# A change to a kernel

A Trainium2 kernel in raw Bass. Each change is traced through the code before it is run; then its result is given, and at the end why.

## The inputs

The reference program's inputs, by name, type and shape:

~~~text
L0_attn_x: float32 [8, 2048, 512]
L0_attn_log_A: float32 [512, 64]
L0_attn_B_param: float32 [512, 64]
L0_attn_C: float32 [512, 64]
L0_attn_D: float32 [512]
L0_ffn_ln_g: float32 [512]
L0_ffn_ln_b: float32 [512]
L0_ffn_w_qkv_l: float32 [512, 1536]
L0_ffn_w_out_l: float32 [512, 512]
L0_ffn_null_q: float32 [512]
L0_ffn_rt_q: float32 [1, 512]
L0_ffn_rt_kv: float32 [1, 512]
L0_ffn_rms_g: float32 [512]
L0_ffn_w_q_h: float32 [512, 512]
L0_ffn_w_kv_h: float32 [512, 8, 128]
L0_ffn_null_kv: float32 [2, 8, 64]
L0_ffn_w_out_h: float32 [512, 512]
~~~

## The kernel

This version passes the check below. Parts that the changes do not touch are left out, as marked.

~~~python
from contextlib import ExitStack
import numpy as np
import concourse.bass as bass
import concourse.mybir as mybir
F32 = mybir.dt.float32
I32 = mybir.dt.int32
U32 = mybir.dt.uint32
BF16 = mybir.dt.bfloat16
F32R = mybir.dt.float32r
ALU = mybir.AluOpType
ACT = mybir.ActivationFunctionType
AX_X = mybir.AxisListType.X
AX_XY = mybir.AxisListType.XY
P = 128
BATCH, SEQ, DIM, STATE = 8, 2048, 512, 64
HEADS, DH = 8, 64
HDH = HEADS * DH
QKV = 3 * HDH
WIN = 64
PAIRS = HEADS // 2
CHUNK = P
NCH = SEQ // CHUNK
TILES = BATCH * NCH
KC = DIM // P
# ... lines 25 to 27 left out
NQ, NKV = 512, 1024
# ... lines 29 to 35 left out
def open_tensors(nc, ctx, dtype=F32):
    def sb(name, shape, dt=dtype):
        return ctx.enter_context(nc.sbuf_tensor(name, shape, dt))
    def ps(name, shape, dt=dtype):
        return ctx.enter_context(nc.psum_tensor(name, shape, dt))
    def sem(name):
        return ctx.enter_context(nc.semaphore(name))
    return sb, ps, sem
def spread(ap, *dims):
    return bass.AP(tensor=ap.tensor, offset=ap.offset, ap=[list(ap.ap[0])] + [list(d) for d in dims])
# ... lines 46 to 59 left out
def prepare_phase(nc, x, log_A, B_param, C, D, keep, kpad, first_group, cb_wide, new_sem, spent):
# ... lines 61 to 63 left out
    with ExitStack() as ctx:
        sb, ps, _ = open_tensors(nc, ctx)
# ... lines 66 to 72 left out
        raw = sb("raw", [P, 3, 2, P])
# ... lines 74 to 101 left out
        with nc.Block() as block:
            @block.sync
            def _(sp):
                for n, a in enumerate((log_A, B_param, C)):
                    rows = a.rearrange("(h p two) n -> p h (two n)", p=P, two=2)
# ... lines 107 to 119 left out
            def _(pool):
# ... lines 121 to 129 left out
            def _(pe):
# ... lines 131 to 146 left out
            def _(act):
# ... lines 148 to 165 left out
            def _(v):
# ... lines 167 to 210 left out
    step(nc.vector.scalar_tensor_tensor(out=mean[:, :], in0=sums[:, :, 1], scalar=float(rest), in1=sums[:, :, 0],
                                        op0=ALU.mult, op1=ALU.add))
# ... lines 213 to 216 left out
    step(nc.vector.scalar_tensor_tensor(out=tmp[:, :], in0=sums[:, :, 1], scalar=float(rest), in1=sums[:, :, 0],
                                        op0=ALU.mult, op1=ALU.add))
    step(nc.vector.tensor_reduce(tmp2[:, :], bn[:, :, :, 2::3], AX_XY, ALU.add))
    step(nc.vector.scalar_tensor_tensor(out=tmp[:, :], in0=tmp[:, :], scalar=P / 2, in1=tmp2[:, :],
                                        op0=ALU.mult, op1=ALU.add))
# ... lines 222 to 228 left out
def conv_homes(sb):
    cols = NCH * BATCH
# ... lines 231 to 244 left out
def conv_phase(nc, x, keep, kpad, x2, homes, xg, first_in, x2_out, load_weights, new_sem, spent):
# ... lines 246 to 248 left out
    with ExitStack() as ctx:
        sb, ps, _ = open_tensors(nc, ctx)
# ... lines 251 to 275 left out
        with nc.Block() as block:
            @block.sync
            def _(sp):
# ... lines 279 to 301 left out
            def _(v):
                HALF = SUB // 2
                def normalise(g, sub, it, par, h):
                    src = xg[g % 2][:, :, :, columns(sub * SUB + h * HALF, HALF)].rearrange("p c b d -> p b c d")
                    dst = xn[par][:, h * HALF:(h + 1) * HALF, :]
# ... lines 307 to 375 left out
            def _(act):
# ... lines 377 to 413 left out
            def _(pool):
# ... lines 415 to 429 left out
            def _(pe):
# ... lines 431 to 451 left out
                def make_y(it, par):
                    pe.wait_ge(toep_made, it + 1)
                    pe.wait_ge(scanned, it + 1)
                    for h in range(2):
# ... lines 456 to 462 left out
                        for i in range(4):
                            for f in pair:
                                q, mine = f % 2 * 4 + i, slice(f // 2 * STATE, (f // 2 + 1) * STATE)
# ... lines 466 to 481 left out
def light_weights_phase(nc, raws, raw_in, w, x2, last_group, x2_out, spent):
    with ExitStack() as ctx:
        sb, ps, sem = open_tensors(nc, ctx)
        g_col, b_col, null_row, raw_rt, raw, raw_o = raws
# ... lines 486 to 497 left out
        with nc.Block() as block:
            @block.gpsimd
            def _(pool):
# ... lines 501 to 503 left out
            def _(sp):
# ... lines 505 to 509 left out
            def _(pe):
# ... lines 511 to 522 left out
            def _(v):
                v.wait_ge(raw_in, RAWS_IN)
                nc.vector.tensor_scalar(g_q[:, :], g_col[:, :], DH ** -0.5, None, ALU.mult).then_inc(dve, 1)
# ... lines 526 to 540 left out
                nc.vector.tensor_tensor(w["out_lo"][:, :, :], raw_o[:, :, :], w["out_hi"][:, :, :].bitcast(F32),
                                        ALU.subtract).then_inc(dve, 1)
                nc.vector.tensor_reduce(rt_mean[:, :], raw_rt, AX_X, ALU.add).then_inc(dve, 1)
                v.wait_ge(dve, RT_SUM)
                nc.vector.tensor_scalar(rt_mean[:, :], rt_mean[:, :], 1.0 / DIM, None, ALU.mult).then_inc(dve, 1)
# ... lines 546 to 553 left out
            def _(act):
# ... lines 555 to 561 left out
                nc.scalar.activation(w["out_hi"][:, :, :], raw_o[:, :, :], ACT.Identity).then_inc(hi_made, 1)
ROUTES = 2
NULL_COLS = 72
ROWS = ROUTES * BATCH
QB, KVB = NQ // P, NKV // P
RING = 8
GT = 4
FIRST = 8
LOOK = 5
STAT_AT = ((0, 1), (2,), (3, 4), (5,))
SLOTS = 6
PER_SEQ = NCH // GT * SLOTS
BIG_BIT = 30
GROUP = GT * P
def product(nc, out, left, right, first=True, last=True):
    (lh, ll), (rh, rl) = left, right
    nc.tensor.matmul(out, lh, rh, start=first, stop=False)
    nc.tensor.matmul(out, lh, rl, start=False, stop=False)
    return nc.tensor.matmul(out, ll, rh, start=False, stop=last)
# ... lines 581 to 592 left out
def light_phase(nc, x2, out, w, keep, s_all, cut, ahead, tables):
# ... lines 594 to 596 left out
    with ExitStack() as ctx:
        sb, ps, sem = open_tensors(nc, ctx)
# ... lines 599 to 618 left out
        xt_hi = sb("l_xt_hi", [P, KC, RING * P], F32R)
        xt_lo = sb("l_xt_lo", [P, KC, RING * P], F32R)
# ... lines 621 to 634 left out
        ps_s = ps("l_ps_s", [P, 2, PAIRS, 2 * P])
# ... lines 636 to 665 left out
        SIDE, MAIN, BOTH = slice(0, WIN), slice(WIN, WIN + P), slice(0, WIN + P)
        def key_runs(j, win):
            at, end = j % RING * P, RING * P
# ... lines 669 to 706 left out
        def rounds(g, j, b):
            if not isinstance(g, int):
                first = j // 2 * 3 + j % 2 * 2
# ... lines 710 to 726 left out
        with nc.Block() as block:
            @block.sync
            def _(sp):
# ... lines 730 to 737 left out
                for slot in range(SLOTS):
                    sp.dma_start(ahead[:, slot, :], x2_t[FIRST + slot]).then_inc(ahead_in[slot], 16)
                sp.wait_ge(x_normed, 1)
                sp.dma_start(xin[:, 0, :], x2_t[2]).then_inc(x_in[0], 16)
                def body(g, j, live, b, routing=False):
# ... lines 743 to 757 left out
                    if not routing:
                        for slot, k in tiles_ahead(j, b):
# ... lines 760 to 762 left out
                            sp.dma_start(ahead[:, slot, :], x2_t[b * PER_SEQ + (FIRST + k + SLOTS)]).then_inc(ahead_in[slot], 16)
# ... lines 764 to 767 left out
            def _(pe):
# ... lines 769 to 776 left out
                def unit(bank, what, made):
                    kind, n, group = what
                    tokens = slice(group % 2 * GROUP, (group % 2 + 1) * GROUP)
                    for k in range(KC):
                        if kind == "v":
                            mine = slice(tokens.start + n * P, tokens.start + (n + 1) * P)
# ... lines 783 to 799 left out
                def scores(j):
                    t = (j - 7) % NCH
                    for pair in range(PAIRS):
                        for h, win in ((0, 0), (1, 1), (0, 1), (1, 0)):
                            rows = slice(h * DH, (h + 1) * DH)
# ... lines 805 to 818 left out
                def turn_side(j):
                    for n in range(HEADS):
                        side, cols = prob[j % 2][:, n // PAIRS, n % PAIRS, SIDE], slice(n * WIN, (n + 1) * WIN)
# ... lines 822 to 835 left out
                pe.wait_ge(zeroed, ZEROED)
# ... lines 837 to 875 left out
                    nc.tensor.matmul(ps_d[:, 0:COLS], tables["before"], tables["equal_c"], start=True, stop=True)
# ... lines 877 to 882 left out
                    nc.tensor.matmul(ps_d[:, 0:COLS], tables["before"], tables["chosen"], start=True, stop=True)
# ... lines 884 to 961 left out
            def _(act):
# ... lines 963 to 967 left out
                def keep_xt(g, j):
                    wait(act, xt_made, g + 1)
                    nc.scalar.activation(xt_hi[:, :, j % RING * P:(j % RING + 1) * P],
                                         ps_c[:, :].rearrange("p (k t) -> p k t", k=KC), ACT.Identity).then_inc(xt_hi_kept, 1)
# ... lines 972 to 974 left out
                def keep_unit(bank, what, kept):
                    if what[0] == "v":
                        nc.scalar.activation(unit_target(what), bank[:, :], ACT.Identity).then_inc(kept, 1)
# ... lines 978 to 980 left out
                act.wait_ge(zeroed, ZEROED)
# ... lines 982 to 1009 left out
                def body(g, j, live, b, routing=False):
# ... lines 1011 to 1029 left out
                    if live(9):
                        wait(act, o_made, g - 8)
                        nc.scalar.activation(at_hi[:, :, :].rearrange("p k t -> p (k t)"), ps_d[:, :],
                                             ACT.Identity).then_inc(o_hi_kept, 1)
                    if live(7):
                        exps(g, (j - 7) % NCH, 0)
                    if live(8):
                        wait(act, main1_made, g - 7)
                        nc.scalar.activation(pt_main[:, 1, :, :].rearrange("p a q -> p (a q)"), ps_a[:, :],
                                             ACT.Identity).then_inc(main1_kept, 1)
# ... lines 1040 to 1049 left out
            def _(v):
                nc.vector.memset(wall[:, :], -1e30).then_inc(zeroed, 1)
                nc.vector.memset(dots[:, :, :].rearrange("p r n -> p (r n)"), 0.0).then_inc(zeroed, 1)
                nc.vector.memset(pt_side[:, :, :, :].rearrange("p h a q -> p (h a q)"), 0.0).then_inc(zeroed, 1)
                nc.vector.memset(val_side[:, :, :].rearrange("p r n -> p (r n)"), 0.0).then_inc(zeroed, 1)
                v.wait_ge(zeroed, ZEROED)
                def keep_xt_lo(g, j):
                    mine = slice(j % RING * P, (j % RING + 1) * P)
                    wait(v, xt_hi_kept, g + 1)
                    nc.vector.tensor_tensor(xt_lo[:, :, mine], ps_c[:, :].rearrange("p (k t) -> p k t", k=KC),
                                            xt_hi[:, :, mine].bitcast(F32), ALU.subtract).then_inc(xt_kept, 1)
                def keep_unit(bank, what, kept):
                    if what[0] == "v":
                        nc.vector.tensor_copy(unit_target(what), bank[:, :]).then_inc(kept, 1)
# ... lines 1064 to 1074 left out
                def squares(first, n, halves, at):
                    step, mean = stat_chain(at), keep["mean2"][:, columns(first, n)]
                    dev, var, square = dev_var[:, 0, 0:n], dev_var[:, 1, 0:n], square_all[:, :, 0:n]
                    wait(v, bn_made, first + n)
# ... lines 1079 to 1117 left out
                def look_ahead(j, b, which):
                    for slot, k in tiles_ahead(j, b)[which:which + 1]:
                        wait(v, ahead_in[slot], b * (16 * NCH // GT) + 16 * (j // GT + 2))
                        nc.vector.bn_stats(bn[:, j // GT % 2, slot, :], ahead[:, slot, :]).then_inc(bn_made, 1)
                        routing_dots(ahead[:, slot, :], dots_before(j, b, k), [dots[:, r, k:k + 1] for r in range(ROUTES)])
                        if k == PER_SEQ - 1:
                            first = b * PER_SEQ + FIRST
# ... lines 1125 to 1131 left out
                def step(ins, at=None):
# ... lines 1133 to 1135 left out
                    v.wait_ge(r_step, r_steps if at is None else at + r_steps)
# ... lines 1137 to 1167 left out
                def between():
                    groups = LOOK * NCH // GT
                    first = TILES - SLOTS
# ... lines 1171 to 1205 left out
                def add_tiles_before():
                    place, count, offset = (tables[n] for n in ("place", "count", "offset"))
# ... lines 1208 to 1306 left out
                def body(g, j, live, b, routing=False):
# ... lines 1308 to 1335 left out
                    if live(9):
                        wait(v, o_hi_kept, g - 8)
                        nc.vector.tensor_tensor(at_lo[:, :, :].rearrange("p k t -> p (k t)"), ps_d[:, :],
                                                at_hi[:, :, :].bitcast(F32).rearrange("p k t -> p (k t)"),
                                                ALU.subtract).then_inc(o_kept, 1)
# ... lines 1341 to 1370 left out
            def _(pool):
# ... lines 1372 to 1379 left out
                pool.wait_ge(zeroed, ZEROED)
                def body(g, j, live, b, routing=False):
# ... lines 1382 to 1389 left out
                    if live(7):
                        t = (j - 7) % NCH
                        wait(pool, inv_made, g - 6)
                        for h in range(2):
                            mine = prob[t % 2][:, h, :, :]
# ... lines 1395 to 1407 left out
                steps(pool, body, make_tables)
def heavy_weights(nc, ctx, rms_g, w_q, w_kv, null_kv, w_out, null_q, w):
    sb, _, sem = open_tensors(nc, ctx)
# ... lines 1411 to 1417 stand in the diff
        sem(f"hw_{n}") for n in ("loaded", "null_in", "zeroed", "g_q", "hi", "lo", "null_hi"))
    LOADS, NULLS = 3, 5
    def parts(k):
        return ((w["q_hi"][:, k, :], w["q_lo"][:, k, :], raw_q[:, k, :], g_q),
                (by_head(w["k_hi"], k), by_head(w["k_lo"], k), raw_kv[:, k, :, 0, :], g_col),
# ... lines 1423 to 1430 stand in the diff
        sp.dma_start(raw_q[:, :, :], w_q.rearrange("(k p) n -> p k n", p=P)).then_inc(loaded, 16)
        sp.dma_start(raw_kv[:, :, :, :, :].rearrange("p k h w d -> p k (h w d)"),
                     w_kv.rearrange("(k p) h n -> p k (h n)", p=P)).then_inc(loaded, 16)
        sp.dma_start(w["out"][:, :, :], w_out.rearrange("(k p) n -> p k n", p=P)).then_inc(null_in, 16)
        for half in range(2):
            sp.dma_start(raw_null[half * DH:(half + 1) * DH, :], null_kv[0].rearrange("h d -> d h"),
                         allow_slow_non_contiguous=True).then_inc(null_in, 16)
        for row, src in ((w["null_v"][:, :], null_kv[1]), (w["null_row"][:, :], null_q)):
# ... lines 1439 to 1451 stand in the diff
            nc.scalar.activation(g_q[:, :], g_col[:, :], ACT.Identity, scale=DH ** -0.5).then_inc(g_q_made, 1)
            act.wait_ge(g_q_made, 1)
        for hi, _, raw, scale in parts(k):
            last = nc.scalar.activation(hi, raw, ACT.Identity, scale=scale[:, k:k + 1])
# ... lines 1456 to 1464 stand in the diff
            last = nc.vector.scalar_tensor_tensor(out=lo, in0=raw, scalar=scale[:, k:k + 1], in1=hi.bitcast(F32),
                                                  op0=ALU.mult, op1=ALU.subtract)
        return last
    return on_sync, on_gpsimd, on_scalar, nulls_on_scalar, on_vector
def routing_phase(nc, tables, keep, lists, weights):
    HI = max(QB, KVB)
    with ExitStack() as ctx:
        sb, ps, sem = open_tensors(nc, ctx)
# ... lines 1473 to 1487 left out
        with nc.Block() as block:
            @block.sync
            def _(sp):
                load_weights(sp)
            @block.gpsimd
            def _(pool):
# ... lines 1494 to 1497 left out
            def _(pe):
# ... lines 1499 to 1508 left out
            def _(act):
                nc.scalar.activation(column_b[:, :], column, ACT.Identity).then_inc(wide_made, 1)
                nc.scalar.activation(steps_wide[:, :, :], spread(steps[:, 0:P], [1, P], [0, NCH]), ACT.Identity).then_inc(wide_made, 1)
                for row in range(ROWS):
# ... lines 1513 to 1515 left out
                    nc.scalar.activation(listed[:, row, :, :].rearrange("p w h -> p (w h)"),
                                         ps_list[row % 4][:, 0:PARTS * HI], ACT.Identity).then_inc(list_kept, 1)
                round_nulls(act)
            @block.vector
            def _(v):
# ... lines 1521 to 1547 left out
                for n, name in enumerate(("factor", "mean", "scale")):
# ... lines 1549 to 1554 left out
def heavy_phase(nc, x2, out, w, keep, lists, shared, val):
    out_rows = out.rearrange("b n d -> (b n) d")
    x2_rows = x2.rearrange("b n d -> (b n) d")
    GROUPS = 1 + NKV // (GT * P)
# ... lines 1559 to 1564 stand in the diff
    HALF = KT // 2
    with ExitStack() as ctx:
        sb, ps, sem = open_tensors(nc, ctx)
        rows_in = [sb(f"h_rows{i}", [P, DIM]) for i in range(SLOTS)]
        at_prob = nc.sbuf_base
        prob = [sb(f"h_prob{i}", [P, NKV]) for i in range(2)]
        at_probs_t = nc.sbuf_base
        probs_t = [sb(f"h_probs_t{i}", [P, KT, P]) for i in range(4)]
# ... lines 1573 to 1581 stand in the diff
        total = sb("h_total", [P, 2, HEADS])
        null_gap = sb("h_null_gap", [P, 2, HEADS])
        null_exp = sb("h_null_exp", [P, 2, HEADS])
        inv = sb("h_inv", [P, 2, HEADS])
        att = sb("h_att", [P, HEADS, DH])
        inv_wide = sb("h_inv_wide", [P, HDH])
        att_sum = sb("h_att_sum", [P, KC * P])
        att_t = sb("h_att_t", [P, KC * P])
        res = [sb("h_res", [P, DIM]), shared]
        ps_s = [ps(f"h_ps_s{i}", [P, 2, 512]) for i in range(2)]
        ps_t = [ps(f"h_ps_t{i}", [P, KT // 2, P]) for i in range(2)]
        ps_o = ps("h_ps_o", [P, KC * P])
        ps_x = ps("h_ps_x", [P, 512])
        gathered = [sem(f"h_gathered{i}") for i in range(SLOTS)]
        res_out = [sem(f"h_res_out{i}") for i in range(2)]
        doubled = [sem(f"h_doubled{a}") for a in range(PAIRS)]
        (normed, xt_turned, xt_hi_kept, xt_kept, projected, hi_kept, lo_kept, v_kept, null_made,
         null_rows_kept, null_rows_turned, null_kept, s_made, max_step, max_made, exp_made, pt_made, pt_kept_dve, pt_kept_act, attended, gap_made,
         null_exp_made, null_part_made, null_turned, null_t_kept, inv_step, inv_wide_made, inv_turned, o_read, att_kept, out_made, res_made) = (
             sem("h_" + n) for n in (
                 "normed xt_turned xt_hi_kept xt_kept projected hi_kept lo_kept v_kept null_made "
                 "null_rows_kept null_rows_turned null_kept s_made max_step max_made exp_made pt_made pt_kept_dve pt_kept_act attended gap_made "
# ... lines 1604 to 1610 left out
        def entry(name, b, n):
            at = b * KVB + n if n < QB else (b + BATCH) * KVB + n - QB
            flat = lists[name][:, :, :].rearrange("p r h -> p (r h)")
            return flat[:, columns(at, 1)]
        def bank(m):
            return ps_s[m % 4 // 2][:, m % 2, :]
        def rows_bank(n):
            at = bank(n) if n < GT else (ps_t[0], ps_t[1], ps_o, ps_x)[n % GT]
            return at if n < GT else at[:, :] if n % GT >= 2 else at[:, :, :].rearrange("p a k -> p (a k)")
        with nc.Block() as block:
            @block.sync
            def _(sp):
                with sp.Fori(0, BATCH) as b:
                    for a in range(PAIRS):
# ... lines 1625 to 1633 stand in the diff
                    out=out_rows, out_offset=bass.IndirectOffsetOnAxis(ap=entry("token", t // QB, t % QB), axis=0),
                    in_=res[t % 2][:, :], in_offset=None, compute_op=ALU.add).then_inc(res_out[t % 2], 16)
            @block.gpsimd
            def _(pool):
                def gather(n):
                    if n >= SLOTS:
                        pool.wait_ge(xt_turned, n - SLOTS + 1)
                    b, t = n // ROWT, n % ROWT
                    nc.gpsimd.indirect_dma_start(
                        out=rows_in[n % SLOTS][:, :], out_offset=None, in_=x2_rows,
                        in_offset=bass.IndirectOffsetOnAxis(ap=entry("token", b, t), axis=0)).then_inc(gathered[n % SLOTS], 16)
                for n in range(SLOTS):
                    gather(n)
                for b in range(BATCH):
                    for n in range(b * ROWT + SLOTS, min((b + 1) * ROWT + SLOTS, BATCH * ROWT)):
                        gather(n)
                    for qt in range(QB):
# ... lines 1651 to 1658 left out
                        nc.gpsimd.tensor_copy(inv_wide[:, :].rearrange("p (h d) -> p h d", h=HEADS),
                                              spread(inv[:, qt % 2, :], [1, HEADS], [0, DH])).then_inc(inv_wide_made, 1)
# ... lines 1661 to 1666 left out
            def _(pe):
                def turn_rows(b, n):
                    pe.wait_ge(normed, b * ROWT + n + 1)
# ... lines 1670 to 1675 left out
                    if n >= 2 * GT:
                        pe.wait_ge(xt_kept, b * ROWT + n - GT + 1)
                    if n == 2 * GT + 3:
                        pe.wait_ge(null_kept, b + 1)
                    for k in range(KC):
                        last = nc.tensor.transpose(rows_bank(n)[:, k * P:(k + 1) * P],
# ... lines 1682 to 1690 stand in the diff
                    for k in range(KC):
                        cols = slice(t * P, (t + 1) * P)
                        last = product(nc, bank(t), (xt_hi[g % 2][:, k, cols], xt_lo[g % 2][:, k, cols]),
# ... lines 1694 to 1705 stand in the diff
                    for qt in range(QB):
                        last = nc.tensor.transpose(ps_x[:, qt * HEADS:(qt + 1) * HEADS], null_rows[:, qt * P:(qt + 1) * P],
                                                   ident[0:HEADS, 0:HEADS])
                    last.then_inc(null_rows_turned, 1)
                def scores(b, i):
                    qt, h = i // HEADS, i % HEADS
                    if i < 2:
# ... lines 1713 to 1723 stand in the diff
                    for half in range(2):
                        if i >= 1:
                            pe.wait_ge((pt_kept_dve, pt_kept_act)[half], b * STEPS + i)
                        for n in range(KT // 2):
                            at = (half * (KT // 2) + n) * P
                            last = nc.tensor.transpose(ps_t[half][:, n, :], prob[i % 2][:, at:at + P], ident[:, :])
                        last.then_inc(pt_made, 1)
                def attend(b, pair, half):
                    qt, k = pair // PAIRS, pair % PAIRS
                    pe.wait_ge((pt_kept_dve, pt_kept_act)[half], b * STEPS + 2 * pair + 2)
                    if k == 0 and half == 0:
                        wait(pe, o_read, b * QB + qt)
                    for n in range(half * HALF, (half + 1) * HALF):
                        for odd in range(2):
# ... lines 1738 to 1761 left out
                def sequence(b, before, after):
                    pe.wait_ge(xt_kept, b * ROWT + GT)
                    for a in range(PAIRS):
# ... lines 1765 to 1769 left out
                        project_t(b, 0, a, w["q_hi"], w["q_lo"], a)
                    for g in range(1, GROUPS):
                        pe.wait_ge(xt_kept, b * ROWT + (g + 1) * GT)
                        for a in range(PAIRS):
                            if g == 1:
                                pe.wait_ge(lo_kept, b * ROWT + a + 1)
                            else:
                                pe.wait_ge(v_kept, b * KT + (g - 2) * GT + a + 1)
                            project_t(b, g, g * 8 - 4 + a, w["k_hi"], w["k_lo"], a)
                        if g == 1:
                            null_scores(b)
                        for t in range(GT):
                            if t == 2 and g + 1 < GROUPS:
                                for n in range((g + 1) * GT, (g + 2) * GT):
                                    turn_rows(b, n)
                            if t == 3 and g + 1 == GROUPS:
                                scores(b, 0)
                            pe.wait_ge(lo_kept, b * ROWT + g * GT + t + 1)
                            project_v(b, g, t)
                            if t == 0 and g == 1:
                                turn_null_rows(b)
                    scores(b, 1)
                    for i in range(STEPS + 2):
                        if i < STEPS:
                            turn_probs(b, i)
# ... lines 1795 to 1801 left out
                        if i >= 3 and i % 2 == 1:
                            for half in range(2):
                                attend(b, (i - 2) // 2, half)
# ... lines 1805 to 1813 left out
            def _(act):
                def keep_rows(b, n):
                    act.wait_ge(xt_turned, b * ROWT + n + 1)
# ... lines 1817 to 1819 left out
                        act.wait_ge(projected, b * 20 + 4)
                    nc.scalar.activation(xt_hi[n // GT % 2][:, :, n % GT * P:(n % GT + 1) * P],
                                         rows_bank(n).rearrange("p (k t) -> p k t", k=KC), ACT.Identity).then_inc(xt_hi_kept, 1)
                def keep_null(b, qt):
# ... lines 1824 to 1835 stand in the diff
                    if i >= 2:
                        act.wait_ge(pt_made, 2 * (b * STEPS + i) - 2)
                    nc.scalar.activation(prob[i % 2][:, :].rearrange("p (a k) -> p a k", a=2), ps_s[i % 2][:, :, :], ACT.Exp,
                                         bias=neg_max[:, qt % 2, h:h + 1],
                                         accum_out=total[:, qt % 2, h:h + 1]).then_inc(exp_made, 1)
                nc.scalar.preload_act_table_set("natural_log_exp_and_others")
                def sequence(b, before, after):
                    for a in range(PAIRS):
# ... lines 1844 to 1853 stand in the diff
                                    keep_rows(b, n)
                            if t == 3 and g + 1 == GROUPS:
                                exponential(b, 0)
                            act.wait_ge(projected, b * 20 + g * 8 + t + 1)
                            nc.scalar.activation(val[:, (g - 1) * GT + t, :], bank(t), ACT.Identity,
                                                 scale=entry("factor", b, g * GT + t)).then_inc(v_kept, 1)
                    for i in range(STEPS):
# ... lines 1861 to 1865 left out
                        nc.scalar.activation(probs_t[i % 4][:, HALF:, :], ps_t[1][:, :, :],
                                             ACT.Identity).then_inc(pt_kept_act, 1)
# ... lines 1868 to 1881 left out
            def _(v):
                def normalise(b, n):
                    slot = n % SLOTS
                    v.wait_ge(gathered[slot], (b * (ROWT // SLOTS) + n // SLOTS + 1) * 16)
                    nc.vector.tensor_scalar(rows_in[slot][:, :], rows_in[slot][:, :], entry("mean", b, n), entry("scale", b, n),
                                            ALU.subtract, ALU.mult).then_inc(normed, 1)
                def keep_rows_lo(b, n):
                    v.wait_ge(xt_hi_kept, b * ROWT + n + 1)
                    at = slice(n % GT * P, (n % GT + 1) * P)
                    nc.vector.tensor_tensor(xt_lo[n // GT % 2][:, :, at], rows_bank(n).rearrange("p (k t) -> p k t", k=KC),
# ... lines 1892 to 1908 stand in the diff
                    v.wait_ge(s_made, b * STEPS + i + 1)
                    nc.vector.tensor_reduce(at, ps_s[i % 2][:, :, :].rearrange("p a k -> p (a k)"), AX_X, ALU.max,
                                            negate=True).then_inc(max_step, 1)
                    v.wait_ge(max_step, b * STEPS + i + 1)
                    nc.vector.tensor_tensor(at, at, neg_null[:, qt, h:h + 1], ALU.min).then_inc(max_made, 1)
                def keep_result(b, qt):
                    v.wait_ge(out_made, b * QB + qt + 1)
                    wait(v, res_out[qt % 2], (b * (QB // 2) + qt // 2) * 16)
                    nc.vector.scalar_tensor_tensor(out=res[qt % 2][:, :], in0=ps_x[:, :], scalar=entry("factor", b, qt),
                                                   in1=w["null_row"][:, :], op0=ALU.mult, op1=ALU.subtract).then_inc(res_made, 1)
# ... lines 1919 to 1922 left out
                def divide(b, qt):
# ... lines 1924 to 1926 left out
                    nc.vector.tensor_tensor(att_t[:, :], ps_x[:, :], att_sum[:, :], ALU.mult).then_inc(att_kept, 1)
                def sequence(b, before, after):
# ... lines 1929 to 1932 left out
                    for a in range(PAIRS):
# ... lines 1934 to 1939 left out
                    for g in range(1, GROUPS):
                        for a in range(PAIRS):
                            keep_lo(b, g * 8 - 4 + a, g * GT + a)
                            if g + 1 < GROUPS:
                                normalise(b, (g + 1) * GT + a)
                        if g == 1:
                            v.wait_ge(null_made, b + 1)
                            nc.vector.tensor_copy(null_rows[:, :], ps_x[0:HEADS, :]).then_inc(null_rows_kept, 1)
                            v.wait_ge(null_rows_turned, b + 1)
                            nc.vector.tensor_scalar(neg_null[:, :, :].rearrange("p q h -> p (q h)"), ps_x[:, 0:STEPS], -1.0, None,
                                                    ALU.mult).then_inc(null_kept, 1)
                            v.wait_ge(null_kept, b + 1)
                        if g + 1 < GROUPS:
                            for n in range((g + 1) * GT, (g + 2) * GT):
# ... lines 1954 to 1956 left out
                    for i in range(STEPS + 2):
# ... lines 1958 to 1972 left out
                        if i % HEADS == HEADS - 3 and i < STEPS:
                            v.wait_ge(max_made, b * STEPS + i + 3)
                            nc.vector.tensor_tensor(null_gap[:, qt % 2, :], neg_max[:, qt % 2, :], neg_null[:, qt, :],
                                                    ALU.subtract).then_inc(gap_made, 1)
# ... lines 1977 to 1994 left out
def ssm_then_routed_attention(nc, x, log_A, B_param, C, D, ln_g, ln_b, w_qkv, w_out, null_q, rt_q, rt_kv,
# ... lines 1996 to 1998 left out
    with ExitStack() as whole:
        sb, _, sem = open_tensors(nc, whole)
# ... lines 2001 to 2003 left out
        with ExitStack() as convolution:
            sb, _, new_sem = open_tensors(nc, convolution)
# ... lines 2006 to 2013 left out
            flat = first_group[:, :, :, :].rearrange("p c b d -> p (c b d)")
            sizes = (KC, KC, DIM, 2 * DIM, KC * QKV, KC * DIM)
            starts = [GROUP_LEN - sum(sizes[n:]) for n in range(len(sizes))]
            g_col, b_col, null_row, raw_rt, raw, raw_o = (flat[:, at:at + size] for at, size in zip(starts, sizes))
            raw_rt = raw_rt.rearrange("p (r n) -> p r n", r=ROUTES)
            raw, raw_o = (a.rearrange("p (k n) -> p k n", k=KC) for a in (raw, raw_o))
            raws = (g_col, b_col, null_row, raw_rt, raw, raw_o)
            def load_weights(sp):
# ... lines 2022 to 2026 left out
                for row, src in ((null_row, null_q), (raw_rt[:, 0], rt_q[0]), (raw_rt[:, 1], rt_kv[0])):
                    sp.dma_start(row, bass.AP(tensor=src.tensor, offset=src.offset,
                                              ap=[[0, P], [1, DIM]])).then_inc(raw_in, 16)
# ... lines 2030 to 2032 left out
        sb, _, _ = open_tensors(nc, whole)
# ... lines 2034 to 2036 left out
        carry = sb("ahead_then_values", [P, SLOTS + ROUTES, DIM])
        ahead, rt = carry[:, 0:SLOTS, :], carry[:, SLOTS:SLOTS + ROUTES, :]
        shared = sb("scores_then_results", [P, DIM])
# ... lines 2040 to 2042 left out
        with ExitStack() as light:
            sb, _, _ = open_tensors(nc, light)
            keep |= {n: sb(n, [P, TILES]) for n in ("rstd2", "shift2", "rstd23", "shift23")}
            w = {"rt": rt, "row": sb("w_row", [P, DIM])}
            w |= {n: sb(f"w_{n}", [P, PAIRS]) for n in ("bias_q", "bias_k")}
            w |= {n: sb(f"w_{n}", [P, KC, QKV], F32R) for n in ("qkv_hi", "qkv_lo")}
            w |= {n: sb(f"w_{n}", [P, KC, DIM], F32R) for n in ("out_hi", "out_lo")}
            light_weights_phase(nc, raws, raw_in, w, x2, last_group, x2_out, spent)
# ... lines 2051 to 2057 stand in the diff
_INS = ["L0_attn_x", "L0_attn_log_A", "L0_attn_B_param", "L0_attn_C", "L0_attn_D", "L0_ffn_ln_g", "L0_ffn_ln_b",
        "L0_ffn_w_qkv_l", "L0_ffn_w_out_l", "L0_ffn_null_q", "L0_ffn_rt_q", "L0_ffn_rt_kv", "L0_ffn_rms_g",
        "L0_ffn_w_q_h", "L0_ffn_w_kv_h", "L0_ffn_null_kv", "L0_ffn_w_out_h"]
_OUT = (BATCH, SEQ, DIM)
# ... lines 2062 to 2075 left out
~~~

## The check

Each version is built for the chip and then run in the instruction-level simulator with its race detector on. The run must end, and the outputs must be finite and agree with the reference within bounds. A version can fail by a data race, a semaphore race, a deadlock, NaN or inf, wrong values, a read of memory that it has not written, or a refusal by the build. The simulator fills memory that was never written with NaN and refuses most reads of bytes that still belong to an earlier tile.

## Change 1, to the kernel above

~~~diff
--- before.py
+++ after.py
@@ -1411,7 +1411,6 @@
     raw_q = sb("hw_raw_q", [P, KC, HDH])
     raw_kv = sb("hw_raw_kv", [P, KC, HEADS, 2, DH])
     raw_null = sb("hw_raw_null", [P, HEADS])
-    null_hi = sb("hw_null_hi", [P, HEADS], F32R)
     g_col = sb("hw_g", [P, KC])
     g_q = sb("hw_g_q", [P, KC])
     loaded, null_in, zeroed, g_q_made, hi_made, lo_made, null_hi_made = (
@@ -1423,8 +1422,11 @@
                 (by_head(w["v_hi"], k), by_head(w["v_lo"], k), raw_kv[:, k, :, 1, :], g_col))
     def by_head(a, k):
         return a[:, k, :].rearrange("p (h d) -> p h d", h=HEADS)
-    def null_column(first, end):
-        return w["null_k"][first:end, :, :].rearrange("p h c -> p (h c)")[:, 0:(HEADS - 1) * (NULL_COLS + 1) + 1:NULL_COLS + 1]
+    def null_columns(a, half):
+        mine = slice(half * DH, half * DH + DH)
+        flat = a[mine, :, :].rearrange("p h c -> p (h c)")
+        step = NULL_COLS + 2
+        return flat[:, half:half + (PAIRS - 1) * step + 1:step], raw_null[mine, half::2]
     def on_sync(sp):
         sp.dma_start(g_col[:, :], rms_g.rearrange("(k p) -> p k", p=P),
                      allow_slow_non_contiguous=True).then_inc(loaded, 16)
@@ -1439,13 +1441,16 @@
             sp.dma_start(row, bass.AP(tensor=src.tensor, offset=src.offset,
                                       ap=[[0, P], [1, DIM]])).then_inc(null_in, 16)
     def on_gpsimd(pool):
-        nc.gpsimd.memset(w["null_k"][:, :, :].rearrange("p h c -> p (h c)").bitcast(F32), 0.0).then_inc(zeroed, 1)
+        for n in ("null_hi", "null_lo"):
+            nc.gpsimd.memset(w[n][:, :, :].rearrange("p h c -> p (h c)").bitcast(F32), 0.0).then_inc(zeroed, 1)
         pool.wait_ge(null_in, 16 * NULLS)
         pool.wait_ge(null_hi_made, 2)
-        pool.wait_ge(zeroed, 1)
-        nc.gpsimd.tensor_tensor(null_column(DH, P), raw_null[DH:P, :], null_hi[DH:P, :].bitcast(F32),
-                                ALU.subtract).then_inc(lo_made, 1)
-        pool.wait_ge(lo_made, 1)
+        pool.wait_ge(zeroed, 2)
+        for half in range(2):
+            lo, raw = null_columns(w["null_lo"], half)
+            hi, _ = null_columns(w["null_hi"], half)
+            nc.gpsimd.tensor_tensor(lo, raw, hi.bitcast(F32), ALU.subtract).then_inc(lo_made, 1)
+        pool.wait_ge(lo_made, 2)
     def on_scalar(act, k):
         if k == 0:
             act.wait_ge(loaded, 16 * LOADS)
@@ -1456,9 +1461,10 @@
         last.then_inc(hi_made, 1)
     def nulls_on_scalar(act):
         act.wait_ge(null_in, 16 * NULLS)
-        act.wait_ge(zeroed, 1)
-        nc.scalar.activation(null_column(0, DH), raw_null[0:DH, :], ACT.Identity).then_inc(null_hi_made, 1)
-        nc.scalar.activation(null_hi[DH:P, :], raw_null[DH:P, :], ACT.Identity).then_inc(null_hi_made, 1)
+        act.wait_ge(zeroed, 2)
+        for half in range(2):
+            hi, raw = null_columns(w["null_hi"], half)
+            nc.scalar.activation(hi, raw, ACT.Identity).then_inc(null_hi_made, 1)
     def on_vector(v, k):
         v.wait_ge(hi_made, k + 1)
         for hi, lo, raw, scale in parts(k):
@@ -1559,6 +1565,7 @@
     ROWT = GT * GROUPS
     KVG = GROUPS - 1
     KT = NKV // P
+    KEYS = GT * P
     SLOTS = 4
     STEPS = QB * HEADS
     LAST = BATCH * QB - 1
@@ -1573,9 +1580,10 @@
         rows_shape = [P, KC, GT * P]
         xt_hi = [sb("h_xt_hi0", rows_shape, F32R), nc.alloc_sbuf_tensor_at("h_xt_hi1", rows_shape, F32R, offset=at_prob)]
         xt_lo = [sb("h_xt_lo0", rows_shape, F32R), nc.alloc_sbuf_tensor_at("h_xt_lo1", rows_shape, F32R, offset=at_probs_t)]
-        q2_hi = sb("h_q2_hi", [P, HEADS, NQ], F32R)
-        q2_lo = sb("h_q2_lo", [P, HEADS, NQ], F32R)
-        k2 = sb("h_k2", [P, HEADS, NKV], F32R)
+        q_hi = sb("h_q_hi", [P, PAIRS, 2, NQ], F32R)
+        q_lo = sb("h_q_lo", [P, PAIRS, 2, NQ], F32R)
+        k_hi = sb("h_k_hi", [P, PAIRS, 2, KEYS], F32R)
+        k_lo = sb("h_k_lo", [P, PAIRS, 2, KEYS], F32R)
         neg_null = sb("h_neg_null", [P, QB, HEADS])
         null_rows = sb("h_null_rows", [HEADS, NQ])
         neg_max = sb("h_neg_max", [P, 2, HEADS])
@@ -1625,9 +1633,9 @@
                         sp.wait_ge(lo_kept, b * ROWT + a + 1)
                         for odd in range(2):
                             mine, other = slice(odd * DH, odd * DH + DH), slice(DH - odd * DH, P - odd * DH)
-                            for q2 in (q2_hi, q2_lo):
-                                sp.dma_start(q2[other, 2 * a + odd, :].bitcast(F32),
-                                             q2[mine, 2 * a + odd, :].bitcast(F32)).then_inc(doubled[a], 16)
+                            for q in (q_hi, q_lo):
+                                sp.dma_start(q[other, a, 1, :].bitcast(F32),
+                                             q[mine, a, 0, :].bitcast(F32)).then_inc(doubled[a], 16)
             def scatter(pool, t):
                 pool.wait_ge(res_made, t + 1)
                 nc.gpsimd.indirect_dma_start(
@@ -1682,9 +1690,12 @@
                                                    rows_in[n % SLOTS][:, k * P:(k + 1) * P], ident[:, :])
                     last.then_inc(xt_turned, 1)
                 def project_t(b, g, m, hi, lo, a):
+                    def columns_of(weights, k):
+                        own = weights[:, k, a * P:(a + 1) * P]
+                        return own if g < 2 else bass.AP(tensor=own.tensor, offset=own.offset + DH,
+                                                         ap=[list(own.ap[0]), [-DH, 2], [1, DH]])
                     for k in range(KC):
-                        cols = slice(a * P, (a + 1) * P)
-                        last = product(nc, bank(m), (hi[:, k, cols], lo[:, k, cols]), (xt_hi[g % 2][:, k, :], xt_lo[g % 2][:, k, :]),
+                        last = product(nc, bank(m), (columns_of(hi, k), columns_of(lo, k)), (xt_hi[g % 2][:, k, :], xt_lo[g % 2][:, k, :]),
                                        k == 0, k == KC - 1)
                     last.then_inc(projected, 1)
                 def project_v(b, g, t):
@@ -1694,12 +1705,9 @@
                                        (w["v_hi"][:, k, :], w["v_lo"][:, k, :]), k == 0, k == KC - 1)
                     last.then_inc(projected, 1)
                 def null_scores(b):
-                    for h in range(HEADS):
-                        if h % 2 == 0:
-                            pe.wait_ge(doubled[h // 2], (b + 1) * 64)
-                        for q2 in (q2_hi, q2_lo):
-                            last = nc.tensor.matmul(ps_x[0:NULL_COLS, :], w["null_k"][:, h, :], q2[:, h, :],
-                                                    start=(h == 0 and q2 is q2_hi), stop=(h == HEADS - 1 and q2 is q2_lo))
+                    for a in range(PAIRS):
+                        last = product(nc, ps_x[0:NULL_COLS, :], (w["null_hi"][:, a, :], w["null_lo"][:, a, :]),
+                                       (q_hi[:, a, 0, :], q_lo[:, a, 0, :]), a == 0, a == PAIRS - 1)
                     last.then_inc(null_made, 1)
                 def turn_null_rows(b):
                     pe.wait_ge(null_rows_kept, b + 1)
@@ -1713,11 +1721,14 @@
                         pe.wait_ge(v_kept, b * KT + KT - 2 + 2 * i)
                     if i >= 2:
                         pe.wait_ge(exp_made, b * STEPS + i - 1)
-                    for half in range(2):
-                        cols, rows = slice(half * 512, half * 512 + 512), slice(qt * P, (qt + 1) * P)
-                        nc.tensor.matmul(ps_s[i % 2][:, half, :], q2_hi[:, h, rows], k2[:, h, cols], start=True, stop=False)
-                        last = nc.tensor.matmul(ps_s[i % 2][:, half, :], q2_lo[:, h, rows], k2[:, h, cols],
-                                                start=False, stop=True)
+                    a, odd, queries = h // 2, h % 2, slice(qt * P, (qt + 1) * P)
+                    if qt == 0:
+                        pe.wait_ge(doubled[a], (b + 1) * 64)
+                    for n, (q, k) in enumerate(((q_hi, k_hi), (q_hi, k_lo), (q_lo, k_hi))):
+                        for half in range(2):
+                            rows = slice((odd ^ half) * DH, (odd ^ half) * DH + DH)
+                            last = nc.tensor.matmul(ps_s[i % 2][:, half, :], q[rows, a, half, queries], k[rows, a, half, :],
+                                                    start=(n == 0), stop=(n == 2))
                     last.then_inc(s_made, 1)
                 def turn_probs(b, i):
                     pe.wait_ge(exp_made, b * STEPS + i + 1)
@@ -1824,12 +1835,9 @@
                     act.wait_ge(null_turned, b * QB + qt + 1)
                     wait(act, att_kept, b * QB + qt)
                     nc.scalar.activation(att_sum[:, :], ps_x[:, :], ACT.Identity).then_inc(null_t_kept, 1)
-                def keep_hi(b, m, dst, cols, n):
+                def keep_hi(b, m, dst):
                     act.wait_ge(projected, b * 20 + m + 1)
-                    for odd in range(2):
-                        mine = slice(odd * DH, odd * DH + DH)
-                        last = nc.scalar.activation(dst[mine, 2 * (m % 4) + odd, cols], bank(m)[mine, :], ACT.Identity)
-                    last.then_inc(hi_kept, 1)
+                    nc.scalar.activation(dst, bank(m), ACT.Identity).then_inc(hi_kept, 1)
                 def exponential(b, i):
                     qt, h = i // HEADS, i % HEADS
                     act.wait_ge(max_made, b * STEPS + i + 1)
@@ -1844,10 +1852,10 @@
                         if a == 3:
                             for n in range(GT, 2 * GT):
                                 keep_rows(b, n)
-                        keep_hi(b, a, q2_hi, slice(0, NQ), a)
+                        keep_hi(b, a, q_hi[:, a, 0, :])
                     for g in range(1, GROUPS):
                         for a in range(PAIRS):
-                            keep_hi(b, g * 8 - 4 + a, k2, slice((g - 1) * GT * P, g * GT * P), a)
+                            keep_hi(b, g * 8 - 4 + a, k_hi[:, a, g - 1, :])
                         for t in range(GT):
                             if t == 2 and g + 1 < GROUPS:
                                 for n in range((g + 1) * GT, (g + 2) * GT):
@@ -1892,17 +1900,9 @@
                                             xt_hi[n // GT % 2][:, :, at].bitcast(F32), ALU.subtract).then_inc(xt_kept, 1)
                 def keep_lo(b, m, n):
                     v.wait_ge(hi_kept, b * ROWT + n + 1)
-                    for odd in range(2):
-                        mine, other = slice(odd * DH, odd * DH + DH), slice(DH - odd * DH, P - odd * DH)
-                        h = 2 * (m % 4) + odd
-                        if n < GT:
-                            last = nc.vector.tensor_tensor(q2_lo[mine, h, :], bank(m)[mine, :],
-                                                           q2_hi[mine, h, :].bitcast(F32), ALU.subtract)
-                        else:
-                            cols = slice((n // GT - 1) * GT * P, n // GT * GT * P)
-                            last = nc.vector.tensor_tensor(k2[other, h, cols], bank(m)[mine, :],
-                                                           k2[mine, h, cols].bitcast(F32), ALU.subtract)
-                    last.then_inc(lo_kept, 1)
+                    g, a = n // GT, n % GT
+                    hi, lo = (q_hi[:, a, 0, :], q_lo[:, a, 0, :]) if g == 0 else (k_hi[:, a, g - 1, :], k_lo[:, a, g - 1, :])
+                    nc.vector.tensor_tensor(lo, bank(m), hi.bitcast(F32), ALU.subtract).then_inc(lo_kept, 1)
                 def maximum(b, i):
                     qt, h = i // HEADS, i % HEADS
                     at = neg_max[:, qt % 2, h:h + 1]
@@ -2051,7 +2051,8 @@
             light_phase(nc, x2, out, w, keep, s_all, cut, ahead, place)
         sb, _, _ = open_tensors(nc, whole)
         w = {n: sb(f"w_{n}", [P, KC, HDH], F32R) for n in ("q_hi", "q_lo", "k_hi", "k_lo", "v_hi", "v_lo")}
-        w |= {"out": sb("w_out_h", [P, KC, DIM]), "null_k": sb("w_null_k", [P, HEADS, NULL_COLS], F32R)}
+        w |= {"out": sb("w_out_h", [P, KC, DIM]), "null_hi": sb("w_null_hi", [P, PAIRS, NULL_COLS], F32R),
+              "null_lo": sb("w_null_lo", [P, PAIRS, NULL_COLS], F32R)}
         w |= {n: sb(f"w_{n}", [P, DIM]) for n in ("null_v", "null_row")}
         routing_phase(nc, place, keep, lists, (rms_g, w_q_h, w_kv_h, null_kv, w_out_h, null_q, w))
         heavy_phase(nc, x2, out, w, keep, lists, shared, carry)
~~~

### Trace

1. Hunks in order.
- `hw_null_hi` ([P, 8] scratch) goes. `null_column` becomes `null_columns(a, half)`, a strided view of a null table paired with `raw_null[mine, half::2]`.
- `on_gpsimd` clears two tables and makes two subtractions: `zeroed` reaches 2, `lo_made` reaches 2. `nulls_on_scalar` waits for `zeroed` 2 and writes `null_hi` twice.
- `KEYS` = 512 is new. `q2_hi`, `q2_lo`, `k2` become `q_hi`, `q_lo`, `k_hi`, `k_lo`, each [P, 4, 2, 512].
- The SP copies go from slot 0 to slot 1 in the other 64 partitions (`doubled`).
- `project_t` swaps the 64-column halves of the weights when g is 2.
- `null_scores` uses `product` over pairs and drops its `doubled` wait. `scores` gains that wait and runs six matmuls of 64 rows.
- `keep_hi` and `keep_lo` become one 128-partition instruction each. The `w` dictionary swaps `null_k` for `null_hi` and `null_lo`.

2. Null table indexing. The flat index of (pair a, column c) is 72a + c. Head 2a+half must land in column 2a+half, so the index is 74a + half. The code gives `step = NULL_COLS + 2` = 74, start `half`, end half + 3·74 + 1. For half=0 this is 0, 74, 148, 222; for half=1 it is 1, 75, 149, 223, inside 288. `half::2` gives heads 0,2,4,6 or 1,3,5,7: four entries, equal counts. `raw_null` is loaded in both 64-row halves by the loop over `half`, so rows 64..127 hold the same d rows. Indexing agrees.

3. Null setup order. Pool: two memsets (`zeroed` 1, 2), then waits for `null_in`, `null_hi_made` 2 and `zeroed` 2. ACT waits for `null_in` and `zeroed` 2, writes `null_hi` twice, reaching 2. Pool's memsets precede all its waits, so there is no cycle. Could an old count on `lo_made` break? The semaphore is local to `heavy_weights`; its only printed uses are the two increments and `pool.wait_ge(lo_made, 2)`, and the returned closures do not export it. The Pool subtractions use SBUF operands only, so Pool's lack of PSUM does not matter here. The two subtractions touch disjoint partitions. The second Pool subtraction reads nothing the first wrote. Heavy-phase reads come after the routing phase's block. Closed.

4. Space. Old: 16 + 16 + 32 KiB. New: 4·16 KiB = 64 KiB. Null tables: 8·72·4 = 2304 bytes before, 2·4·72·4 = 2304 after; 32 bytes of scratch removed. No growth. The aliases at `at_prob` and `at_probs_t` keep their sizes.

5. Projection layout. For g=0 and g=1, `own` is columns a·128..a·128+127, so output rows 0..63 are head 2a and 64..127 head 2a+1. For g=2 the pattern starts at `own.offset + DH` with [-64, 2], [1, 64]: columns 64..127 then 0..63. Rows 0..63 become the odd head, rows 64..127 the even. Lowest address is `own.offset`, highest is offset + 127: in bounds. The weight tensors are F32R, so the rebuilt AP keeps the dtype. Partitions come from dim 0 alone, as the Trainium skill's SBUF page demands; the later dims step within a partition. Is a two-run stationary operand legal? It names 128 columns, matching the 128 output partitions. The Trainium skill's TensorE page gives a column-step range that −64 lies within, but does not say how a two-run weight is split for fast load. Some build risk stays; no printed line shows a refusal.

6. `keep_hi`: g=1, a=0: m=4, `bank(4)` = `ps_s[0][:, 0, :]`; g=2, a=3: m=15, `ps_s[1][:, 1, :]`. Both are [P, 512], as is `k_hi[:, a, g - 1, :]`. `keep_lo(b, g*8-4+a, g*GT+a)`: n=4 gives g=1, a=0; n=11 gives g=2, a=3. The wait `b * ROWT + n + 1` counts one `hi_kept` per call, 12 a batch, as before. Only one input of the subtraction is in PSUM. The calls for q are left out, but the signature is unchanged.

7. Doubling. odd=0: mine 0:64, other 64:128, so slot 1 rows 64..127 hold the even head; odd=1 fills rows 0..63 with the odd head. All of slot 1 is written. Source slot 0 is complete at `lo_kept >= b*12+a+1`, since the vector waits for `hi_kept` first. Four DMAs add 64 to `doubled[a]`; `(b + 1) * 64` is the full count. Can batch b+1 contribute early? Its copies need `lo_kept` of b+1, which needs PE's projection of b+1 after `scores` of b has waited. Closed.

8. Scores. i=0: a=0, odd=0; half 0 uses rows 0..63, slot 0, even head on both sides; half 1 uses rows 64..127, slot 1: q even by the copy, k even by the swapped weights. i=1: half 0 rows 64..127 odd, half 1 rows 0..63 odd. i=31: qt=3, a=3, odd=1, queries 384..511. Keys of half h are projection group h+1, the same key order as the old `cols`. Start is at n=0 and stop at n=2 for each half.

9. Do the two row tiles collide in PSUM? The PSUM page forbids different row tiles in one bank and quadrant at once. Each half is 2 KiB, its own bank. The next step uses the other `ps_s`; i+2 has the same `odd`, so each bank always meets the same row tile, and `exp_made` stands between. The interleaved groups use separate banks, so neither `start` clears the other's bits. Against projections, `v_kept` >= b·8+6 at i=0 covers banks 0 and 1; i=1 requires b·8+8. Closed.

10. First reads of k. `scores(b, 0)` is issued at g=2, t=3, before that trip's `lo_kept` wait. It needs only pair 0 of both groups: `lo_kept >= b*12+9` was met at t=0. The later heads follow the wait for b·12+12. For q, `doubled[a]` is awaited at i = 0..7, covering every pair before qt=1 skips the wait. SP's copies need `lo_kept` of q alone, so no cycle with PE arises.

11. `null_scores` without `doubled`: does it read unfinished q? It reads slot 0 only, and follows the g=1 loop with `pe.wait_ge(lo_kept, b * ROWT + a + 1)` for a=0..3. That orders both hi and lo. Rows 0..63 times columns 2a, rows 64..127 times 2a+1, zeros elsewhere: output row h is head h. `start` is true once. `ps_x` is free through `xt_kept >= b*12+8`.

12. Reuse in b+1. ACT overwrites `q_hi` slot 0 while the DMA or PE of b reads it? ACT waits for `projected` of b+1. MATMULs complete in program order per the TensorE page, and PE's stream met all four `doubled` waits in `scores` of b. The vector follows via `hi_kept`. `k_hi`/`k_lo` follow the same chain, vector reads being covered by PE's `lo_kept` waits. Possible hoisting lies in omitted lines; the printed `sequence` issues q projections at its start.

13. Values. The lo·lo terms disappear from scores and null scores; that is the same three-term form `product` uses in `project_t` and `project_v`, a residue of second order. The copied slot is bit-exact.

14. Weighing: no count, layout or ordering fault was found. The riskiest new access is the slot-1 q read in `scores`, closed by `pe.wait_ge(doubled[a], (b + 1) * 64)`. What remains is the build's acceptance of the two-run stationary pattern. The forecast is a pass.

Verdict before the run: it passes the check (chance of passing: 86 in 100).

### Result

The version was refused by the build.

~~~text
AssertionError: matmul: the stationary operand (lhsT) lowers to [[2048, 128], [-64, 2], [1, 64]], which must be a [K, M] pattern with exactly one free dimension (got 3 dims including the partition dim); slice or rearrange lhsT so its free dims merge (the compiler back end: "RHS AP can only have one free dimension")
  line 1615, in sequences: body(0, False, True)
  line 1789, in sequence: project_t(b, g, g * 8 - 4 + a, w["k_hi"], w["k_lo"], a)
  line 1698, in project_t: last = product(nc, bank(m), (columns_of(hi, k), columns_of(lo, k)), (xt_hi[g % 2][:, k, :], xt_lo[g % 2][:, k, :]),
  line 578, in product: nc.tensor.matmul(out, lh, rh, start=first, stop=False)
~~~

## Trying a fix

The build refuses a stationary operand of [[2048, 128], [-64, 2], [1, 64]]. 2048 is `KC * HDH`, the row of a weight table; the last two pairs come from `ap=[list(own.ap[0]), [-DH, 2], [1, DH]]` in `columns_of`, used when `g` is 2. Columns 64..127 followed by 0..63 cannot merge, so two free dimensions remain where one is allowed. Step 5 left this risk open without settling it.

The second key group must still reach `k_hi` and `k_lo` with its 64-row halves exchanged. Two matmuls of 64 columns would serve, but the Trainium skill's PSUM page says float32r matmuls force the full column group. Exchanging at evacuation is safer: the old `keep_lo` already wrote `k2[other]` from `bank(m)[mine, :]`. The other stationary operands printed in the change have one free dimension.

~~~diff
--- before.py
+++ after.py
@@ -1691,10 +1691,7 @@
                     last.then_inc(xt_turned, 1)
                 def project_t(b, g, m, hi, lo, a):
-                    def columns_of(weights, k):
-                        own = weights[:, k, a * P:(a + 1) * P]
-                        return own if g < 2 else bass.AP(tensor=own.tensor, offset=own.offset + DH,
-                                                         ap=[list(own.ap[0]), [-DH, 2], [1, DH]])
                     for k in range(KC):
-                        last = product(nc, bank(m), (columns_of(hi, k), columns_of(lo, k)), (xt_hi[g % 2][:, k, :], xt_lo[g % 2][:, k, :]),
+                        cols = slice(a * P, (a + 1) * P)
+                        last = product(nc, bank(m), (hi[:, k, cols], lo[:, k, cols]), (xt_hi[g % 2][:, k, :], xt_lo[g % 2][:, k, :]),
                                        k == 0, k == KC - 1)
                     last.then_inc(projected, 1)
@@ -1836,7 +1833,12 @@
                     wait(act, att_kept, b * QB + qt)
                     nc.scalar.activation(att_sum[:, :], ps_x[:, :], ACT.Identity).then_inc(null_t_kept, 1)
-                def keep_hi(b, m, dst):
+                def keep_hi(b, m, dst, swapped=False):
                     act.wait_ge(projected, b * 20 + m + 1)
-                    nc.scalar.activation(dst, bank(m), ACT.Identity).then_inc(hi_kept, 1)
+                    if swapped:
+                        for at in (0, DH):
+                            last = nc.scalar.activation(dst[DH - at:P - at, :], bank(m)[at:at + DH, :], ACT.Identity)
+                    else:
+                        last = nc.scalar.activation(dst, bank(m), ACT.Identity)
+                    last.then_inc(hi_kept, 1)
                 def exponential(b, i):
                     qt, h = i // HEADS, i % HEADS
@@ -1856,5 +1858,5 @@
                     for g in range(1, GROUPS):
                         for a in range(PAIRS):
-                            keep_hi(b, g * 8 - 4 + a, k_hi[:, a, g - 1, :])
+                            keep_hi(b, g * 8 - 4 + a, k_hi[:, a, g - 1, :], g == 2)
                         for t in range(GT):
                             if t == 2 and g + 1 < GROUPS:
@@ -1903,5 +1905,12 @@
                     g, a = n // GT, n % GT
                     hi, lo = (q_hi[:, a, 0, :], q_lo[:, a, 0, :]) if g == 0 else (k_hi[:, a, g - 1, :], k_lo[:, a, g - 1, :])
-                    nc.vector.tensor_tensor(lo, bank(m), hi.bitcast(F32), ALU.subtract).then_inc(lo_kept, 1)
+                    if g == 2:
+                        for at in (0, DH):
+                            other = slice(DH - at, P - at)
+                            last = nc.vector.tensor_tensor(lo[other, :], bank(m)[at:at + DH, :],
+                                                           hi[other, :].bitcast(F32), ALU.subtract)
+                    else:
+                        last = nc.vector.tensor_tensor(lo, bank(m), hi.bitcast(F32), ALU.subtract)
+                    last.then_inc(lo_kept, 1)
                 def maximum(b, i):
                     qt, h = i // HEADS, i % HEADS
~~~

Every projection now has one contiguous run of 128 stationary columns, and slot 1 of the keys is still exchanged, so `scores` keeps its opposite row tiles. `hi_kept` and `lo_kept` still rise once a call, on the last instruction, and no space is added. The new risk is the vector subtraction whose PSUM and SBUF inputs start 64 partitions apart; only one input lies in SBUF. A fault hidden behind the refusal is also possible. Chance of passing: 78 in 100.

The patched version passed the check.

The run confirms that the refusal is gone and that the subtraction with inputs 64 partitions apart passes the check; the patched version was not run on a chip. The patch cures the fault. It gives up the one-instruction `keep_hi` and `keep_lo` for the second key group, which now take two each, and the exchange inside the projection. The rejected alternative of two 64-column matmuls was not tried.

## Why change 1 failed

The deciding rule comes from the build's message: `matmul` takes its stationary operand as a [K, M] pattern with one free dim. Two free dims merge only when the outer step equals the inner run's length times its step, here 64. Before the change, every group passed the plain slice `hi[:, k, cols]`, one run of step 1, so the rule was always met.

On a chip. The build refuses this version, so no program exists and nothing reaches a chip.

The trace in hindsight. Step 5 reached the deciding place and let it through. It asked whether the two-run pattern is legal and answered "It names 128 columns, matching the 128 output partitions". A matching element count does not show that the pattern has a legal form.

It also said −64 lies within the column-step range of the TensorE page. That range is for fast weight load and concerns the single step between columns. Here −64 is the step between two runs; within a run the step is 1, and from the end of the first run to the start of the second it is −127. No single column step exists.

The two free dims could be read in `columns_of` before the run. Steps 5 and 14 kept the point only as a residual build risk, and step 14 forecast a pass. The patched version bears out what steps 6 and 8 need: one `hi_kept` and one `lo_kept` per call, and keys with exchanged halves in slot 1.

To carry over. When a change hands `matmul` a new stationary pattern, sliced or hand-built, write out its [step, count] pairs and check that all free dims merge into one; swapped halves of a column block do not. A matching count of columns says nothing about that.
